# A change to a kernel

A Trainium2 kernel in Tile for eight cores. Each change is traced through the code before it is run; then its result is given, and at the end why.

## The inputs

From the reference program:

~~~python
kernel_name = 'mk_conv_preact_d1_conv_nchw128_15c5c1'
_drawn_inputs = setup_float32
def setup_float32(seed: int = 0):
    np.random.seed(seed)
    _w = jnp.asarray
    def _rec_inputs():
        import jax
        import jax.numpy as jnp
        _gk = jax.random.key(0)
        x = -9.26e-05 + 0.9999 * jax.random.normal(jax.random.fold_in(_gk, 1), (128, 128, 48, 48), jnp.float32)
        return x
    x = _rec_inputs()
    def _L0_conv_setup():
        import jax, jax.numpy as jnp
        import numpy as np
        B, H, W = (128, 48, 48)
        CEN_IN, CEN_OUT, DIR_IN, DIR_OUT, CEN_K, DIR_K = (32, 32, 24, 24, 3, 5)
        C_IN = CEN_IN + 4 * DIR_IN
        def _dwconv(x, k):
            C = x.shape[1]
            return jax.lax.conv_general_dilated(x, k[:, None], window_strides=(1, 1), padding='SAME', dimension_numbers=('NCHW', 'OIHW', 'NCHW'), feature_group_count=C)
        key = jax.random.key(0)
        ks = jax.random.split(key, 8)
        s = 0.1
        return {'x': jax.random.normal(ks[0], (B, C_IN, H, W), dtype=jnp.float32), 'cen_tensor': jax.random.normal(ks[1], (CEN_IN, CEN_K, CEN_K), dtype=jnp.float32) * s, 'dir_tensor': jax.random.normal(ks[2], (DIR_IN, DIR_K), dtype=jnp.float32) * s, 'cen2cen': jax.random.normal(ks[3], (CEN_OUT, CEN_IN), dtype=jnp.float32) * s, 'par2cen': jax.random.normal(ks[4], (CEN_OUT, DIR_IN), dtype=jnp.float32) * s, 'dia2cen': jax.random.normal(ks[5], (CEN_OUT, DIR_IN), dtype=jnp.float32) * s, 'cen2dir': jax.random.normal(ks[6], (DIR_OUT, CEN_IN), dtype=jnp.float32) * s, 'dir2dir': jax.random.normal(ks[7], (DIR_OUT, DIR_IN), dtype=jnp.float32) * s}
    _L0_conv_all = _L0_conv_setup()
    _L0_conv_in = {k: v for k, v in _L0_conv_all.items() if k in ('cen_tensor', 'dir_tensor', 'cen2cen', 'par2cen', 'dia2cen', 'cen2dir', 'dir2dir', )}
    del _L0_conv_all
    return {
        "x": x,
        "L0_conv_cen_tensor": _L0_conv_in["cen_tensor"],
        "L0_conv_dir_tensor": _L0_conv_in["dir_tensor"],
        "L0_conv_cen2cen": _L0_conv_in["cen2cen"],
        "L0_conv_par2cen": _L0_conv_in["par2cen"],
        "L0_conv_dia2cen": _L0_conv_in["dia2cen"],
        "L0_conv_cen2dir": _L0_conv_in["cen2dir"],
        "L0_conv_dir2dir": _L0_conv_in["dir2dir"],
    }
def setup_float32(seed=0):
    import zlib
    import numpy as np
    out = dict(_drawn_inputs(seed))
    spreads = {}
    factors = {}
    for name, (base, spread) in spreads.items():
        noise = np.random.default_rng([zlib.crc32(name.encode()), seed]).standard_normal(out[name].shape)
        drawn = base * np.exp(spread * noise) if base else spread * noise
        out[name] = jnp.asarray(drawn.astype(out[name].dtype))
    for name, factor in factors.items():
        out[name] = (out[name] * factor).astype(out[name].dtype)
    return out
def setup_inputs():
    return {k: jnp.asarray(v).astype(jnp.bfloat16) for k, v in setup_float32(0).items()}
~~~

## The kernel

This version passes the check below.

~~~python
import numpy as np
from concourse import mybir
import concourse.bass as bass
from concourse.expressions import smin, smax
from concourse.libnrt import PhysicalAddress, logical_to_physical_core_id, get_dma_mask_from_physical
bf = mybir.dt.bfloat16
f32 = mybir.dt.float32
ET = mybir.EngineType
AF = mybir.ActivationFunctionType
OP = mybir.AluOpType
HW = 2304
NSLOT = 21
OWN = 4
NBUF = 4
def input_shard_spec():
    return {}
def taps():
    c = [(dy, dx) for dy in (-1, 0, 1) for dx in (-1, 0, 1)]
    c.sort(key=lambda t: t != (0, 0))
    lst = [(0, (t[0] + 1) * 3 + t[1] + 1, t[0], t[1]) for t in c]
    dirs = {2: lambda k: (0, k - 2), 3: lambda k: (k - 2, 0), 4: lambda k: (k - 2, k - 2), 1: lambda k: (k - 2, 2 - k)}
    for seg in (2, 3, 4, 1):
        for k in (0, 1, 3, 4, 2):
            lst.append((seg, k) + dirs[seg](k))
    return lst
TAPS = taps()
NT = len(TAPS)
PER = 2 * NT
SEG_C0 = (0, 96, 32, 56, 80)
def slot_first(s):
    return 1 if s == 0 else 9 + 7 * (s - 1) if s < OWN else 30 + 6 * (s - OWN) - 1
def skipped(s):
    return 8 if s == 0 or s == NSLOT - 1 else 4 + s % 4
def image_of(s, pid):
    if s == NSLOT - 1:
        return {1: 0, 2: 126, 3: 127}[pid]
    return slot_first(s) + pid - (1 if pid > skipped(s) else 0)
def entries(s):
    return [c for c in range(1, 8) if not (c == skipped(s) or (s == NSLOT - 1 and c > 3))]
def local(ch):
    return ch if ch < 32 else ch - 96 if ch >= 104 else (ch - 32) % 24
def seg_of(ch):
    return 0 if ch < 32 else (2, 3, 4, 1)[(ch - 32) // 24]
def kernel(tc, ins, outs):
    nc = tc.nc
    x = ins["x"]
    out = outs[0]
    ov = out.rearrange("b c h w -> b c (h w)")
    W = {k.replace("L0_conv_", ""): v for k, v in ins.items()}
    pid = nc.sync.partition_id()
    e = np.zeros((32, 8, 128), np.float32)
    for k in range(32):
        e[k, 0, k] = 1
    for j in range(4):
        for k in range(24):
            e[k, 1, 32 + 24 * j + k] = 1
            e[k, 2 + j, 32 + 24 * j + k] = 1
    for q in range(4):
        for k in range(32):
            e[k, 6, 32 * q + k] = 1
            if k < 24:
                e[k, 7, 32 * q + 8 + k] = 1
    consts = nc.inline_tensor(e.astype(mybir.dt.np(bf)))
    fc = np.zeros((128, 128 + 10 + 5), np.float32)
    for ch in range(128):
        for m in range(128):
            if local(ch) // 4 == (m % 32) // 4:
                fc[ch, m] = 0.25
        fc[ch, 128 + 2 * seg_of(ch): 130 + 2 * seg_of(ch)] = 1.0
    for p in range(128):
        l = p % 32
        for s in range(5):
            pad = (s == 1 and l < 8) or (s >= 2 and l >= 24)
            fc[p, 138 + s] = 1.0 if pad else 1e-5
    fcd = nc.inline_tensor(fc)
    with tc.sbuf_pool(name="one", bufs=1) as one, tc.sbuf_pool(name="op", bufs=5) as opool, \
            tc.sbuf_pool(name="sm", bufs=3) as sm, tc.sbuf_pool(name="rv", bufs=3) as rvp, \
            tc.psum_pool(name="cv", bufs=7) as cvp, tc.psum_pool(name="sp", bufs=1) as spp:
        cst = one.tile([32, 8, 128], bf, name="cst")
        fct = one.tile([128, 143], f32, name="fct")
        z = one.tile([32, 7, 4, 32], bf, name="z")
        zt = one.tile([32, 14], bf, name="zt")
        tapv = one.tile([128, 19], f32, name="tapv")
        at = [one.tile([128, 128], bf, name=f"at{s}") for s in range(5)]
        wt = [one.tile([128, 128], bf, name=f"wt{t}") for t in range(NT)]
        raws = [one.tile([128, 5, 16, 48], bf, name=f"raw{k}") for k in range(NBUF)]
        ress = [one.tile([128, HW], bf, name=f"res{k}") for k in range(NBUF)]
        dummy = one.tile([128, 1], f32, name="dummy")
        def image_ap(i):
            if i == NSLOT - 1:
                idx = smin(smax(126 * pid - 126, 0), 127)
            else:
                sk = skipped(i)
                idx = pid + slot_first(i)
                if sk < 8:
                    idx = idx - smin(smax(pid - sk, 0), 1)
            return x[bass.ds(idx, 1)]
        def load(i):
            raw, res = raws[i % NBUF], ress[i % NBUF]
            b = image_ap(i)
            cond = None if i < OWN else (pid > 0)
            if i == 0:
                for h in range(2):
                    src = bass.AP(b.tensor, b.offset + 1152 * h, [[HW, 128], [1, 1152]])
                    nc.sync.dma_start(out=res[:, 1152 * h:1152 * h + 1152], in_=src)
            else:
                nc.sync.dma_start(out=res[:], in_=b.rearrange("b c h w -> (b c) (h w)"), cond=cond)
            if i < NSLOT - 1:
                for s in (0, 2, 3, 4, 1):
                    src = bass.AP(b.tensor, b.offset + (SEG_C0[s] * HW - 96), [[576, 4], [HW, 32], [1, 768]])
                    dst = raw[:, s].rearrange("p a b -> p (a b)")
                    nc.sync.dma_start(out=dst, in_=src, cond=cond)
                return
            for s0, ns, c0, cs in ((0, 2, 0, 96), (2, 3, 32, 24)):
                for q in range(4):
                    r0, r1 = max(12 * q - 2, 0), min(12 * q + 14, 48)
                    l0 = r0 - (12 * q - 2)
                    n = (r1 - r0) * 48
                    src = bass.AP(b.tensor, b.offset + (c0 * HW + r0 * 48), [[HW, 32], [cs * HW, ns], [1, n]])
                    dst = raw[32 * q:32 * q + 32, s0:s0 + ns, l0:l0 + r1 - r0, :].rearrange("p s a b -> p s (a b)")
                    nc.sync.dma_start(out=dst, in_=src, cond=cond)
        bns = {}
        def bn(i, k):
            if k == 0:
                bns[i] = sm.tile([128, 6, 6], f32, name="bn")
            nc.vector.bn_stats(out=bns[i][:, k], in_=ress[i % NBUF][:, 384 * k:384 * k + 384])
        def aggr(i):
            mv = sm.tile([128, 2], f32, name="mv")
            st = sm.tile([128, 5, 2], f32, name="st")
            nc.vector.bn_aggr(out=mv[:], in_=bns.pop(i)[:].rearrange("p a b -> p (a b)"))
            nc.vector.scalar_tensor_tensor(out=mv[:, 1:2], in0=mv[:, 0:1], scalar=mv[:, 0:1], in1=mv[:, 1:2], op0=OP.mult, op1=OP.add)
            nc.vector.tensor_tensor(out=st[:], in0=fct[:, 128:138].rearrange("p (a b) -> p a b", b=2),
                                    in1=mv[:].unsqueeze(1).broadcast_to([128, 5, 2]), op=OP.mult)
            return st
        def stats_mm(st):
            sp = spp.tile([128, 5, 2], f32, name="sp")
            nc.tensor.matmul(sp[:].rearrange("p a b -> p (a b)"), fct[:, 0:128], st[:].rearrange("p a b -> p (a b)"), start=True, stop=True)
            return sp
        def post1(sp):
            m2 = sm.tile([128, 5], f32, name="m2")
            sd = sm.tile([128, 5], f32, name="sd")
            mean = sm.tile([128, 5], f32, name="mean")
            nc.vector.tensor_copy(out=mean[:], in_=sp[:, :, 0])
            nc.vector.scalar_tensor_tensor(out=m2[:], in0=mean[:], scalar=-1.0, in1=mean[:], op0=OP.mult, op1=OP.mult)
            nc.vector.tensor_tensor(out=m2[:], in0=sp[:, :, 1], in1=m2[:], op=OP.add)
            nc.vector.scalar_tensor_tensor(out=m2[:], in0=m2[:], scalar=0.0, in1=fct[:, 138:143], op0=OP.max, op1=OP.add)
            nc.scalar.sqrt(out=sd[:], in_=m2[:])
            return mean, sd
        def post2(i, mean, sd, order):
            raw = raws[i % NBUF]
            rs = sm.tile([128, 5], f32, name="rs")
            nbias = sm.tile([128, 5], f32, name="nbias")
            nc.vector.reciprocal(out=rs[:], in_=sd[:])
            nc.vector.scalar_tensor_tensor(out=nbias[:], in0=mean[:], scalar=-1.0, in1=rs[:], op0=OP.mult, op1=OP.mult)
            for s, eng in order:
                v = raw[:, s].rearrange("p a b -> p (a b)")
                if eng == "v":
                    nc.vector.tensor_scalar(out=v, in0=v, scalar1=rs[:, s:s + 1], scalar2=nbias[:, s:s + 1], op0=OP.mult, op1=OP.add)
                else:
                    nc.scalar.activation(out=v, in_=v, func=AF.Identity, scale=rs[:, s:s + 1], bias=nbias[:, s:s + 1])
        def setup_dma():
            nc.vector.memset(z[:], 0.0)
            nc.vector.memset(zt[:], 0.0)
            nc.vector.memset(dummy[:], 1.0)
            nc.gpsimd.dma_start(out=cst[:], in_=consts[:])
            nc.gpsimd.dma_start(out=fct[:], in_=fcd[:])
            nc.scalar.dma_start(out=zt[:, 0:9], in_=W["cen_tensor"].rearrange("c a b -> c (a b)"))
            nc.scalar.dma_start(out=zt[0:24, 9:14], in_=W["dir_tensor"][:])
            for k, nm in enumerate(("cen2cen", "cen2dir", "par2cen", "dir2dir", "dia2cen")):
                o, n = W[nm].shape
                wb = W[nm][:]
                nc.scalar.dma_start(out=z[0:o, k, :, 0:n], in_=bass.AP(wb.tensor, wb.offset, [[n, o], [0, 4], [1, n]]))
            nc.gpsimd.tensor_copy(out=z[:, 5, :, 8:32], in_=z[:, 3, :, 0:24])
            nc.gpsimd.tensor_copy(out=z[:, 6, :, 8:32], in_=z[:, 4, :, 0:24])
            nc.scalar.sqrt(out=dummy[:], in_=dummy[:])
        def setup_w1():
            rep = lambda m: z[:, m].rearrange("p a b -> p (a b)")
            tp = spp.tile([128, 19], f32, name="sp")
            nc.tensor.matmul(tp[:, 0:14], cst[:, 6], zt[:], start=True, stop=True)
            nc.tensor.matmul(tp[:, 14:19], cst[:, 7], zt[:, 9:14], start=True, stop=True)
            nc.scalar.copy(out=tapv[:], in_=tp[:])
            comp = {0: ((0, 0), (1, 1)), 2: ((2, 0), (3, 2)), 3: ((2, 0), (3, 3)), 4: ((4, 0), (3, 4)), 1: ((6, 0), (5, 5))}
            for s in (0, 2, 3, 4, 1):
                ps = cvp.tile([128, 512], f32, name="cv")
                for n, (m, ei) in enumerate(comp[s]):
                    nc.tensor.matmul(ps[:, 0:128], rep(m), cst[:, ei], start=(n == 0), stop=(n == 1))
                nc.scalar.copy(out=at[s][:], in_=ps[:, 0:128])
        def tap_weights(eng, ts):
            for t in ts:
                s, k, dy, dx = TAPS[t]
                col = k if s == 0 else (14 + k if s == 1 else 9 + k)
                sc = tapv[:, col:col + 1]
                if eng == "a":
                    nc.scalar.activation(out=wt[t][:], in_=at[s][:], func=AF.Copy, scale=sc)
                else:
                    e = nc.vector if eng == "v" else nc.gpsimd
                    e.tensor_scalar(out=wt[t][:], in0=at[s][:], scalar1=sc, scalar2=None, op0=OP.mult)
        ps_of, o_of = {}, {}
        def step(q, g):
            i, r = divmod(g, PER)
            ch, t = divmod(r, NT)
            raw, res = raws[i % NBUF], ress[i % NBUF]
            if t == 0:
                ps_of[q] = cvp.tile([128, 512], f32, name="cv")
            ps = ps_of[q]
            s, k, dy, dx = TAPS[t]
            ra, rb = 12 * q + 6 * ch, 12 * q + 6 * ch + 6
            a = max(ra, -dy, 0) - ra
            b = min(rb, 48 - dy) - ra
            ca, cb = max(0, -dx), min(48, 48 - dx)
            pv = ps[:, 0:288].rearrange("p (a b) -> p a b", b=48)[:, a:b, ca:cb]
            l = 6 * ch + 2
            rv = raw[32 * q:32 * q + 32, s, l + a + dy:l + b + dy, ca + dx:cb + dx]
            nc.tensor.matmul(pv, wt[t][32 * q:32 * q + 32, :], rv, start=(t == 0), stop=(t == NT - 1))
            if t == NT - 1:
                sl = slice(ra * 48, rb * 48)
                if i == 0:
                    if (i, ch) not in o_of:
                        o_of[(i, ch)] = opool.tile([128, 4, 288], bf, name=f"oh{ch}", bufs=1)
                    ot = o_of[(i, ch)][:, q]
                else:
                    if i not in o_of:
                        o_of[i] = opool.tile([128, HW], bf, name="o")
                    ot = o_of[i][:, sl]
                nc.vector.tensor_tensor(out=ot, in0=ps[:, 0:288], in1=res[:, sl], op=OP.add)
        nround = [0]
        def issue_round(s, half=None):
            ents = entries(s)
            recv = rvp.tile([128, 6, HW], bf, name="recv")
            rflat = recv[:].rearrange("p a b -> p (a b)")
            wid = HW if half is None else HW // 2
            slot = lambda j, n=1: rflat[:, j * wid:(j + n) * wid]
            if half is not None:
                groups = [[1], [2, 3], [4, 5], [6, 7]]
            else:
                groups = [[c for c in ents if c < 4], [c for c in ents if c >= 4]]
            groups = [g for g in groups if g]
            par = nround[0] % 2
            nround[0] += 1
            with tc.collective(replica_groups=[list(range(8))], shared_outs=[recv[:]], sems=len(groups), stream=f"s{par}",
                               alternate_barrier_sems=True) as cc:
                for arm in tc.SwitchCoreId([ET.Pool, ET.SP], n=128):
                    r = arm.logical % 8
                    tgt = arm.logical - r
                    if r == 0:
                        if half is not None:
                            oh = ov[image_of(s, 0)].rearrange("c (q k n) -> c k q n", q=4, k=2)[:, half]
                            for q in range(4):
                                nc.sync.dma_start(out=oh[:, q], in_=o_of[(0, half)][:, q])
                        elif s < OWN:
                            nc.sync.dma_start(out=ov[image_of(s, 0)], in_=o_of[s][:])
                        cc.wait_entry_barrier(synchronizes=[])
                        for gi, g in enumerate(groups):
                            j0, n = ents.index(g[0]), len(g)
                            cc.wait_inc(cc.sems[gi], sum(16 if c < 4 else 8 for c in g), acquire=[slot(j0, n)])
                            imgs = [image_of(s, c) for c in g]
                            if half is not None:
                                for k in range(n):
                                    dst = ov[imgs[k]].rearrange("c (q k n) -> c k q n", q=4, k=2)[:, half]
                                    nc.sync.dma_start(out=dst, in_=slot(j0 + k).rearrange("p (q n) -> p q n", q=4))
                            elif imgs == list(range(imgs[0], imgs[0] + n)):
                                nc.sync.dma_start(out=ov[imgs[0]:imgs[0] + n].rearrange("b c f -> c b f"),
                                                  in_=slot(j0, n).rearrange("p (b f) -> p b f", b=n))
                            else:
                                for k in range(n):
                                    nc.sync.dma_start(out=ov[imgs[k]], in_=slot(j0 + k))
                    elif r in ents:
                        d = logical_to_physical_core_id(tgt, 0)
                        pa = PhysicalAddress.from_phys(d, 0)
                        m = get_dma_mask_from_physical(arm.pa.phys, d)
                        gi = [k for k, g in enumerate(groups) if r in g][0]
                        src = o_of[s][:] if half is None else o_of[(0, half)][:].rearrange("p a b -> p (a b)")
                        cc.remote_dma(slot(ents.index(r)), src, remote_sem=cc.sems[gi], pid=pa.pnc,
                                      routing_id=arm.pa.rid, dma_engine_mask=m)
                    else:
                        cc.wait_entry_barrier(synchronizes=[])
        STEADY = ((0, "v"), (2, "a"), (3, "a"), (4, "a"), (1, "a"))
        FIRST = ((0, "v"), (2, "a"), (3, "v"), (4, "a"), (1, "v"))
        N = NSLOT
        with tc.manual_schedule(engines={ET.PE, ET.DVE, ET.Activation}):
            load(0)
            setup_dma()
            load(1)
            load(2)
            setup_w1()
            for k in range(6):
                bn(0, k)
            st0 = aggr(0)
            tap_weights("a", range(12))
            tap_weights("p", range(20, NT))
            tap_weights("v", range(12, 16))
            m0, s0 = post1(stats_mm(st0))
            post2(0, m0, s0, FIRST)
            tap_weights("v", range(16, 20))
            for k in range(6):
                bn(1, k)
            st = aggr(1)
            for t in range(PER * N + 21):
                i, r = divmod(t, PER)
                if i < N:
                    if r == 22 and i + 3 < N:
                        load(i + 3)
                    if r in (29, 36, 43, 50, 51, 57) and i + 2 < N:
                        bn(i + 2, (29, 36, 43, 50, 51, 57).index(r))
                    if i + 1 < N:
                        if r == 7 and i > 0:
                            st = aggr(i + 1)
                        if r == (14 if i else 26):
                            ms = post1(stats_mm(st))
                        if r == (21 if i else 31):
                            post2(i + 1, *ms, STEADY if i else FIRST)
                for q in range(4):
                    g = t - 7 * q
                    if 0 <= g < PER * N:
                        step(q, g)
                if t == 49:
                    issue_round(0, 0)
                if r == 21 and i >= 1:
                    issue_round(i - 1, 1 if i == 1 else None)
            issue_round(N - 1)
~~~

## The check

Each version is built for the chip and then run in the instruction-level simulator with its race detector on. The run must end, and the outputs must be finite and agree with the reference within bounds. A version can fail by a data race, a semaphore race, a deadlock, NaN or inf, wrong values, a read of memory that it has not written, or a refusal by the build. The simulator fills memory that was never written with NaN and refuses most reads of bytes that still belong to an earlier tile. Tile gives a tile its slot at its first write; tiles of one tag take their slots in the order in which the code first writes them, while other ready work may be reordered; a deadlock over slots is found when the kernel is built.

## Change 1, to the kernel above

~~~diff
--- before.py
+++ after.py
@@ -10,8 +10,18 @@
 OP = mybir.AluOpType
 HW = 2304
 NSLOT = 21
-OWN = 4
+OWN = 3
 NBUF = 4
+STAG = 3
+EXCL = {0: ()}
+for _s in range(1, 20):
+    EXCL[_s] = (1,) if _s % 4 == 0 else (4 + (_s - _s // 4) % 4,)
+EXCL[20] = (5, 6, 7)
+ACTIVE = [[c for c in range(8) if c not in EXCL[s] and (c > 0 or s < OWN)] for s in range(NSLOT)]
+FIRST_IMG = [1]
+for _s in range(NSLOT - 2):
+    FIRST_IMG.append(FIRST_IMG[-1] + len(ACTIVE[_s]))
+assert FIRST_IMG[-1] + len(ACTIVE[NSLOT - 2]) == 125 and len(ACTIVE[NSLOT - 1]) == 4
 def input_shard_spec():
     return {}
 def taps():
@@ -27,16 +37,12 @@
 NT = len(TAPS)
 PER = 2 * NT
 SEG_C0 = (0, 96, 32, 56, 80)
-def slot_first(s):
-    return 1 if s == 0 else 9 + 7 * (s - 1) if s < OWN else 30 + 6 * (s - OWN) - 1
-def skipped(s):
-    return 8 if s == 0 or s == NSLOT - 1 else 4 + s % 4
-def image_of(s, pid):
+def image_of(s, core):
     if s == NSLOT - 1:
-        return {1: 0, 2: 126, 3: 127}[pid]
-    return slot_first(s) + pid - (1 if pid > skipped(s) else 0)
+        return {1: 0, 2: 125, 3: 126, 4: 127}[core]
+    return FIRST_IMG[s] + ACTIVE[s].index(core)
 def entries(s):
-    return [c for c in range(1, 8) if not (c == skipped(s) or (s == NSLOT - 1 and c > 3))]
+    return [c for c in ACTIVE[s] if c > 0]
 def local(ch):
     return ch if ch < 32 else ch - 96 if ch >= 104 else (ch - 32) % 24
 def seg_of(ch):
@@ -88,11 +94,10 @@
         dummy = one.tile([128, 1], f32, name="dummy")
         def image_ap(i):
             if i == NSLOT - 1:
-                idx = smin(smax(126 * pid - 126, 0), 127)
+                idx = smin(smin(smax(1000 * pid - 1000, 0), pid + 123), 127)
             else:
-                sk = skipped(i)
-                idx = pid + slot_first(i)
-                if sk < 8:
+                idx = pid + (FIRST_IMG[i] - (0 if i < OWN else 1))
+                for sk in EXCL[i]:
                     idx = idx - smin(smax(pid - sk, 0), 1)
             return x[bass.ds(idx, 1)]
         def load(i):
@@ -162,17 +167,17 @@
             nc.vector.memset(z[:], 0.0)
             nc.vector.memset(zt[:], 0.0)
             nc.vector.memset(dummy[:], 1.0)
-            nc.gpsimd.dma_start(out=cst[:], in_=consts[:])
-            nc.gpsimd.dma_start(out=fct[:], in_=fcd[:])
             nc.scalar.dma_start(out=zt[:, 0:9], in_=W["cen_tensor"].rearrange("c a b -> c (a b)"))
             nc.scalar.dma_start(out=zt[0:24, 9:14], in_=W["dir_tensor"][:])
+            nc.gpsimd.dma_start(out=cst[:], in_=consts[:])
             for k, nm in enumerate(("cen2cen", "cen2dir", "par2cen", "dir2dir", "dia2cen")):
                 o, n = W[nm].shape
                 wb = W[nm][:]
-                nc.scalar.dma_start(out=z[0:o, k, :, 0:n], in_=bass.AP(wb.tensor, wb.offset, [[n, o], [0, 4], [1, n]]))
+                nc.gpsimd.dma_start(out=z[0:o, k, :, 0:n], in_=bass.AP(wb.tensor, wb.offset, [[n, o], [0, 4], [1, n]]))
+            nc.gpsimd.dma_start(out=fct[:], in_=fcd[:])
+            nc.scalar.sqrt(out=dummy[:], in_=dummy[:])
             nc.gpsimd.tensor_copy(out=z[:, 5, :, 8:32], in_=z[:, 3, :, 0:24])
             nc.gpsimd.tensor_copy(out=z[:, 6, :, 8:32], in_=z[:, 4, :, 0:24])
-            nc.scalar.sqrt(out=dummy[:], in_=dummy[:])
         def setup_w1():
             rep = lambda m: z[:, m].rearrange("p a b -> p (a b)")
             tp = spp.tile([128, 19], f32, name="sp")
@@ -232,6 +237,8 @@
             slot = lambda j, n=1: rflat[:, j * wid:(j + n) * wid]
             if half is not None:
                 groups = [[1], [2, 3], [4, 5], [6, 7]]
+            elif s < OWN:
+                groups = [[1], [2, 3], [c for c in ents if c >= 4]]
             else:
                 groups = [[c for c in ents if c < 4], [c for c in ents if c >= 4]]
             groups = [g for g in groups if g]
@@ -288,33 +295,33 @@
             st0 = aggr(0)
             tap_weights("a", range(12))
             tap_weights("p", range(20, NT))
-            tap_weights("v", range(12, 16))
+            tap_weights("v", range(12, 15))
             m0, s0 = post1(stats_mm(st0))
             post2(0, m0, s0, FIRST)
-            tap_weights("v", range(16, 20))
+            tap_weights("v", range(15, 20))
             for k in range(6):
                 bn(1, k)
-            st = aggr(1)
-            for t in range(PER * N + 21):
+            BN_AT = (38, 41, 44, 47, 50, 53)
+            for t in range(PER * N + 3 * STAG):
                 i, r = divmod(t, PER)
                 if i < N:
-                    if r == 22 and i + 3 < N:
+                    if r == 12 and i + 3 < N:
                         load(i + 3)
-                    if r in (29, 36, 43, 50, 51, 57) and i + 2 < N:
-                        bn(i + 2, (29, 36, 43, 50, 51, 57).index(r))
+                    if r in BN_AT and i + 2 < N:
+                        bn(i + 2, BN_AT.index(r))
                     if i + 1 < N:
-                        if r == 7 and i > 0:
+                        if r == (9 if i else 17):
                             st = aggr(i + 1)
-                        if r == (14 if i else 26):
+                        if r == (17 if i else 24):
                             ms = post1(stats_mm(st))
-                        if r == (21 if i else 31):
+                        if r == (25 if i else 27):
                             post2(i + 1, *ms, STEADY if i else FIRST)
                 for q in range(4):
-                    g = t - 7 * q
+                    g = t - STAG * q
                     if 0 <= g < PER * N:
                         step(q, g)
-                if t == 49:
+                if t == NT + 3 * STAG:
                     issue_round(0, 0)
-                if r == 21 and i >= 1:
+                if r == 10 and i >= 1:
                     issue_round(i - 1, 1 if i == 1 else None)
             issue_round(N - 1)
~~~

### Trace

**1. The hunks in order.**
- Constants: `OWN` goes 4 to 3, and `STAG = 3`, `EXCL`, `ACTIVE` and `FIRST_IMG` appear, with an assert.
- `image_of` and `entries` use the tables in place of `slot_first` and `skipped`.
- `image_ap`: new register expressions. They index `x` in DRAM.
- `setup_dma`: the five `z` DMAs and the `fct` DMA move on or along the gpsimd queue, and the dummy `sqrt` moves up.
- `issue_round`: three groups for `s < OWN`, touching `cc.sems` and slots of `recv`.
- Main loop: stagger 7 to 3, with new positions for `tap_weights`, `load`, `bn`, `aggr`, `post1`, `post2` and `issue_round`. These touch `raws`, `ress`, tags `cv`, `sp`, `bn`, `st`, `o`, `oh0`, `oh1`.

**2. The tables.** `EXCL` for 1 to 8 is 5, 6, 7, 1, 4, 5, 6, 1. `ACTIVE` has 8 cores at s=0, 7 at s=1 and 2, 6 at s=3 to 19, 4 at s=20. `FIRST_IMG` is 1, 9, 16, 23, 29, ..., with `FIRST_IMG[19]` = 23 + 16·6 = 119. The assert reads 119 + 6 = 125 and holds. Images 1 to 124 plus {0, 125, 126, 127} make 128, each once.

**3. Do loads match the output images?** Slot 1, core 6: `idx` = 6 + 9 − 1 = 14, and `ACTIVE[1].index(6)` = 5 gives 14. Slot 4 (core 1 excluded), core 2: 2 + 28 − 1 = 29, index 0 gives 29. Slot 20: pid 1 gives 0, pid 2 gives min(1000, 125) = 125, pid 3 gives 126, pid 4 gives 127, pid 7 is clamped to 127. The largest regular index is slot 19, pid 7: 7 + 118 − 0 = 125, because 7 is not above `sk` 7. Indices agree and stay in bounds.

**4. Rounds and semaphores.** Slot 1 has `ents` 1, 2, 3, 4, 6, 7 and groups [1], [2,3], [4,6,7]: waits of 16, 32 and 24, matching the per-core weights 16 and 8 in the unchanged `sum(16 if c < 4 else 8 ...)`. Slot 4 has [2,3] and [4..7], waits 32 and 32. Slot 20 has [1,2,3] and [4], images [0,125,126] stored one by one through the `else` branch, then [127]. `sems=len(groups)` follows. `recv` holds 6 full slots and at most 6 are used; the halves of slot 0 need 7·1152 = 8064 of 13824 elements. Closed.

**5. Stagger and rounds.** `NT` = 29, `PER` = 58. Quarter 3 finishes the first half of image 0 at g = 28, t = 37; `issue_round(0, 0)` is at t = 38. Image i−1 ends at t = 58i + 8; its round is at r = 10. The loop ends at t = 58·21 + 8, and the final `issue_round(N - 1)` follows. All four quarters of each source are written before its round is traced. Four `cv` groups are open at once out of 7 buffers, and the order of first writes is the code order on PE, with evacuations on DVE in the same order. No cycle.

**6. Statistics order.** `aggr(1)` is at t = 17, `post1` at 24, `post2(1)` at 27, and image 1 starts at t = 58. For i = 1: `bn(3, 0..5)` at r = 38 to 53, then at i = 2 `aggr(3)` r = 9, `post1` r = 17, `post2(3)` r = 25, and image 3 starts at t = 174. `load(i + 3)` at r = 12 reuses the buffers of image i−1, last read at r = 8. Order is sound.

**7. Setup DMAs.** `memset(z)` precedes the `z` DMAs in the code, and the `tensor_copy` into `z[:, 5]` and `z[:, 6]` follows the DMAs into `z[:, 3]` and `z[:, 4]`. The gpsimd queue may issue DMAs, and Tile adds the waits. `fct` is first read by `aggr(0)`, later in the code. `tap_weights("v", range(12, 15))` and `range(15, 20)` still cover 12 to 19. Closed.

**8. What else depends on `OWN`?** `cond = None if i < OWN else (pid > 0)` guards every load of slot i. Who first writes each of the four buffers on core 0?
- `raws[0]`, `ress[0]`: load(0), no condition.
- `raws[1]`, `ress[1]`: load(1), no condition.
- `raws[2]`, `ress[2]`: load(2), no condition.
- `raws[3]`, `ress[3]`: load(3), now with `cond` = `pid > 0`, false on core 0.

With `OWN` = 4, load(3) was unconditional, so every buffer held real data on core 0 before the conditional loads began. With 3 and `NBUF` = 4, the fourth pair is left out. Later users of the pair are slots 7, 11, 15 and 19, all conditional.

**9. Does another line write those bytes?** `ress[k]` is written only in `load`. `raws[k]` is also written by `post2`, in place, from itself. There is no memset of either; `setup_dma` clears only `z`, `zt` and `dummy`. Pool `one` gives each name its own tile, so no other tile fills them.

**10. Does core 0 read them?** The compute is not under a core switch: only `issue_round` uses `SwitchCoreId`. At t = 58 + 38 = 96 core 0 runs `nc.vector.bn_stats(out=bns[i][:, k], in_=ress[i % NBUF][:, 384 * k:384 * k + 384])` for image 3, on `ress[3]`. Those bytes are the fill value NaN. `bn_stats` writes NaN into the `bn` tile, then `aggr(3)` passes it to `mv` and `st`, the `stats_mm` matmul spreads it, and `post2(3)` writes NaN-scaled `raw`.

**11. Does NaN reach an output?** Core 0 stores its own `o_of[s]` only for `s < OWN`, so `o_of[3]` is never sent, and slot 4 uses buffer 0 with fresh statistics. The outputs would stay finite, but NaN arises inside the run on core 0 from t = 96. Image 4 onward on core 0 reads stale but finite data in buffers 0, 1 and 2.

**12. Weighing.** Indices, rounds, PSUM slots and order close. One fault stands: core 0 never fills `raws[3]` and `ress[3]`, and it reads them on every schedule. The cause is a read of unwritten bytes; since such bytes are filled with NaN rather than refused, it is expected to show as NaN on the way, first in `bn_stats` of slot 3, with the unwritten-read label as the near alternative. It would pass only if unused NaN on core 0 were tolerated.

Verdict before the run: it produces NaN or inf (chance of passing: 13 in 100).

### Result

The version read memory that it had not written, or went out of bounds.

~~~text
concourse.bass_interp.WorkerFailure: Worker process crashed during simulation: 1 (exit code 1)
Worker 1 raised RuntimeError: Attempt to read data for sbuf tensor res3_162 (id: 52) accessed memory that's uninitialized
~~~

## Trying a fix

Steps 8 to 10 found this fault. The message names `res3` (printed as `res3_162`, id 52), the buffer `ress[3]`: on core 0 `load(3)` is conditional once `OWN` is 3, and `bn_stats` still reads it. Worker 1 is the simulator's process label, not evidence that core 1 skipped a load.

~~~diff
--- before.py
+++ after.py
@@ -104,5 +104,5 @@
             raw, res = raws[i % NBUF], ress[i % NBUF]
             b = image_ap(i)
-            cond = None if i < OWN else (pid > 0)
+            cond = None if i < max(OWN, NBUF) else (pid > 0)
             if i == 0:
                 for h in range(2):
~~~

The first four loads now run on every core, so all `raws` and `ress` are filled before conditional loads start. Core 0 takes image 0 + 23 - 1 = 22 at slot 3, in bounds with its halo, and never stores that result. No tile or semaphore count changes. The remaining risk is a race or wrong values in the later rounds or the new stagger, which the early stop could have hidden; the traced indices and counts close. Chance of passing: 84 in 100.

The patched version passed the check.

The run confirms that filling `ress[3]` and `raws[3]` on core 0 removes the refused read and that the new stagger, groups and rounds pass with it; the patched version was not run on a chip. The patch cures the fault without added waits in the code. It keeps `OWN = 3` and gives up only the skipped slot 3 load on core 0, six DMAs for a result that is discarded. No other place needs mending.

## Why change 1 failed

The deciding rule, that a read of unwritten SBUF bytes such as `bn_stats` makes here is refused even when its result is discarded, comes from the check and its message. Before the change `OWN = 4` equalled `NBUF = 4`, so each buffer's first load was unconditional. The likely refused read is `bn(3, 0)`, though the message names no instruction.

By the code a chip's outputs would be unharmed (not run): core 0 stores its own image only for `s < OWN`, and `start=(t == 0)` overwrites PSUM, as the Trainium skill's PSUM page states. Only the checker objects, so the patch is needed for the check and changes no output.

The trace in hindsight. The cause reached is the real one, but the failure was expected as NaN, with the unwritten read only as "the near alternative". Step 8 decided it, by listing the first writer of each buffer; step 9 closed it, and step 10 found the reader.

Step 10 is false at "`bn_stats` writes NaN into the `bn` tile": the read of `res3` is refused, and `bn(3, 0)` is its first reader in the code, so no NaN reaches `aggr(3)` or `post2(3)`. Step 11 is false at "NaN arises inside the run on core 0 from t = 96": the run stops at the refused read. Its "Image 4 onward on core 0 reads stale but finite data in buffers 0, 1 and 2" leaves out images 7, 11, 15 and 19, which use buffer 3. Step 12 is false at "filled with NaN rather than refused". These steps guessed at how the simulator treats such a read.

The trace named no second fault, and the patched version showed none.

To carry over. When a change lowers the count of unconditional loads, compare it with the number of rotating buffers: every buffer that each core reads needs a first write on that core, even if the result is discarded.
